# A change to a kernel

A Trainium2 kernel in raw Bass. Each change is traced through the code before it is run; then its result is given, and at the end why.

## The inputs

From the reference program:

~~~python
kernel_name = 'mk_xattn_seq_d2_seqx_r4_f3f353'
~~~

The reference program's inputs, by name, type and shape:

~~~text
x: float32 [8, 100, 512]
ctx_2048: float32 [8, 361, 512]
L0_xattn_w_q: float32 [512, 512]
L0_xattn_w_k: float32 [512, 512]
L0_xattn_w_v: float32 [512, 512]
L0_xattn_w_o: float32 [512, 512]
L0_xattn_alpha: float32 []
L1_xattn_ln1_scale: float32 [512]
L1_xattn_ln1_offset: float32 [512]
L1_xattn_wq1: float32 [512, 2048]
L1_xattn_bq1: float32 [2048]
L1_xattn_wk1: float32 [512, 2048]
L1_xattn_bk1: float32 [2048]
L1_xattn_wv1: float32 [512, 2048]
L1_xattn_bv1: float32 [2048]
L1_xattn_wo1: float32 [2048, 512]
L1_xattn_bo1: float32 [512]
L1_xattn_bias_k1: float32 [1, 1, 16, 128]
L1_xattn_bias_v1: float32 [1, 1, 16, 128]
L1_xattn_ln2_scale: float32 [512]
L1_xattn_ln2_offset: float32 [512]
L1_xattn_wq2: float32 [512, 2048]
L1_xattn_bq2: float32 [2048]
L1_xattn_wk2: float32 [512, 2048]
L1_xattn_bk2: float32 [2048]
L1_xattn_wv2: float32 [512, 2048]
L1_xattn_bv2: float32 [2048]
L1_xattn_wo2: float32 [2048, 512]
L1_xattn_bo2: float32 [512]
L1_xattn_bias_k2: float32 [1, 1, 16, 128]
L1_xattn_bias_v2: float32 [1, 1, 16, 128]
L1_xattn_ln_mlp_scale: float32 [512]
L1_xattn_ln_mlp_offset: float32 [512]
L1_xattn_w_fc1: float32 [512, 2048]
L1_xattn_b_fc1: float32 [2048]
L1_xattn_w_fc2: float32 [2048, 512]
L1_xattn_b_fc2: float32 [512]
~~~

## The kernel

This version passes the check below. Parts that the changes do not touch are left out, as marked.

~~~python
from contextlib import ExitStack
import numpy as np
import concourse.bass as bass
from concourse import mybir
F32 = mybir.dt.float32
F32R = mybir.dt.float32r
ACT = mybir.ActivationFunctionType
ALU = mybir.AluOpType
AX_X = mybir.AxisListType.X
P = 128
B, L, D = 8, 100, 512
S = 361
T = S + 1
H = 16
DC = D // P
HALVES = 2
TURNS = HALVES
NB = B // HALVES
N = NB * L
NQ = N // 2
CH = 121
CHUNKS = [(0, CH), (CH, CH), (2 * CH, T - 2 * CH)]
LAYERS = 2
FB = 16
EPS = 1e-5
HEAD_SCALE = float(P) ** -0.5
FULL_SCALE = float(D) ** -0.5
BQ, BK, BV, BIAS_K = range(4)
SCALE_COL, OFFSET_COL, RES_COL = range(3)
BLK = 125
SLOTS = 5
RING = SLOTS * L
BLOCKS = [(j * BLK, min(BLK, H * L - j * BLK)) for j in range(-(-H * L // BLK))]
UNITS = [(0, 1), (2, 3), (4, 5), (6, 7), (8, 9), (10, 11, 12)]
WIDE = 350
PT_STEP = BLK + 1
STEPS = [(k, b) for k in range(len(UNITS)) for b in range(NB)]
LATE = (2, 4)
ASIDE = (7, 12, 15)
PIECES = {
# ... lines 41 to 53 left out
PLACES = ["start"] + [(k, b, place) for k, b in STEPS for place in "amb"] + ["last turn", "last attend", "end"]
KINDS = "qkvo"
def pieces(place):
    return [(word[0], int(word[1:])) for word in PIECES.get(place, "").split()]
ORDER = [piece for place in PLACES for piece in pieces(place)]
W_AT = {piece: i for i, piece in enumerate(ORDER)}
OUTPUTS = {"q": 1, "k": DC, "v": 1, "o": DC}
R_AT = {piece: sum(OUTPUTS[kind] for kind, _ in ORDER[:i]) for i, piece in enumerate(ORDER)}
R_LAYER = sum(OUTPUTS[kind] for kind, _ in ORDER)
W_LAYER = len(ORDER)
WBUFS = 4
KEYS = 4
CTX_COLUMNS_AT = (5, 7, 9, 11)
CTX_ROWS_AT = (6, 8, 10, 12)
MEAN_AFTER, CENTRED_AFTER, SQUARED_AFTER, SQUARES_AFTER = 0, (1, 2), (2, 3), 3
ROOTS_AFTER, INVERTED_AFTER, SCALED_AFTER = 4, (6, 8), (10, 12)
STAGES = 2
TURNED = [(k, b, x) for k, b in STEPS for x in range(len(UNITS[k]))]
SCORED = sorted(TURNED, key=lambda at: (at[0], *((at[2], at[1]) if at[0] in LATE and at[1] < 2 else (2, at[1])), at[2]))
T_AT = {at: i for i, at in enumerate(TURNED)}
S_AT = {at: i for i, at in enumerate(SCORED)}
S_LAYER = len(S_AT)
PARTS = [2 if len(unit) == 2 else DC for unit in UNITS]
U_AT = {(k, b): sum(PARTS[kk] for kk, _ in STEPS[:i]) for i, (k, b) in enumerate(STEPS)}
U_LAYER = sum(PARTS[k] for k, _ in STEPS)
def made_in_order():
    def products(place):
        return [("y", R_AT[piece] + m) for piece in pieces(place) for m in range(OUTPUTS[piece[0]])]
    def attended(k, b):
        return [("u", U_AT[k, b] + part) for part in range(PARTS[k])]
    order, before = products("start"), []
    for k, b in STEPS:
        order += products((k, b, "a")) + products((k, b, "m")) + before + products((k, b, "b"))
        before = attended(k, b)
    return order + products("last turn") + products("last attend") + before + products("end")
MADE = made_in_order()
M_AT = {made: i for i, made in enumerate(MADE)}
MBUFS = 5
UNIT_OF = [next(k for k, unit in enumerate(UNITS) if sum(BLOCKS[unit[-1]]) >= (h + 1) * L) for h in range(H)]
def build(nc, xT_d, ctxT_d, ctx_d, l0w_d, alpha_d, head_w_d, cols_d, rows_d, norm_d, mlp_w_d, mlp_b_d, out_d):
    s0_d = nc.dram_tensor("s0_scratch", (H * N,), F32).ap()
    diff_d = nc.dram_tensor("diff_scratch", (LAYERS * H, P), F32).ap()
    dv_d = nc.dram_tensor("dv_scratch", (2, LAYERS * H * P), F32).ap()
    with ExitStack() as ctx:
        def sb(name, shape, dt=F32, stack=ctx):
            return stack.enter_context(nc.sbuf_tensor(name, shape, dt))
        def split(name, shape, stack=ctx):
            return sb(name + "_hi", shape, F32R, stack), sb(name + "_lo", shape, F32R, stack)
        def sem(name):
            return ctx.enter_context(nc.semaphore(name))
# ... lines 104 to 120 left out
        r_hi = sb("ctx_rows_hi", [P, NB * 3, D], F32R)
# ... lines 122 to 132 left out
        with ExitStack() as single:
# ... lines 134 to 136 left out
            with ExitStack() as batches:
                x1 = sb("x1", [P, DC, N], F32, batches)
                x1_hi, x1_lo = split("x1", [P, DC, N], batches)
                p0_hi, p0_lo = split("p0", [P, 2, 3, L], batches)
                u_rows = sb("u_rows", [P, 2, D], F32, batches)
                prob0 = sb("prob0", [P, 2, T], F32, batches)
                w0 = sb("w0", [P, DC, LAYERS * H], F32, batches)
            sb("l0w_space", [P, 4 * DC * D], F32, single)
            qk_hi, qk_lo = split("w_qk", [P, DC, D], single)
            vo_hi, vo_lo = split("w_vo", [P, DC, D], single)
# ... lines 147 to 171 left out
        aside_hi, aside_lo = split("aside", [P, N])
        with ExitStack() as before_layers:
            key_stage = sb("key_stage", [P, KEYS, D], F32, before_layers)
        w_hi, w_lo = zip(*[split(f"wbuf{j}", [P, D]) for j in range(WBUFS)])
        stage = [sb(f"stage{j}", [P, D]) for j in range(STAGES)]
        psum = ctx.enter_context(nc.psum_tensor("psum", [P, 8, 512], F32))
        bank = [psum[:, j, :] for j in range(8)]
        S_BANK, PT_BANK, M_BANK = 0, 2, 3
        def sems(names):
            return [sem(n) for n in names.split()]
        const_ready, const0, rows_clear = sems("const_ready const0 rows_clear")
        alpha_ld, cols_ld, mlp_b_ld = sems("alpha_ld cols_ld mlp_b_ld")
        x_ld = [sem(f"x_ld{j}") for j in range(2)]
# ... lines 185 to 187 left out
        l0w_ld = [sem(f"l0w_ld{j}") for j in range(2 * DC)]
        x_hi_s, x_lo_s, ct_hi_s, ct_lo_s, cr_hi_s, cr_lo_s = sems("x_hi_s x_lo_s ct_hi_s ct_lo_s cr_hi_s cr_lo_s")
        lw_mm, lw_hi, lw_lo, lq_mm, lq_hi, lq_lo, lr_mm, lr_hi, lr_done = sems(
            "lw_mm lw_hi lw_lo lq_mm lq_hi lq_lo lr_mm lr_hi lr_done")
        ls_mm, ls_max, ls_neg, ls_exp, ls_rcp, ls_norm = sems("ls_mm ls_max ls_neg ls_exp ls_rcp ls_norm")
        lp_mm, lp_hi, lp_lo, lu_mm, lu_copied, lt_mm, lu_hi, lu_lo = sems("lp_mm lp_hi lp_lo lu_mm lu_copied lt_mm lu_hi lu_lo")
        rows_ld, diff_s, diff_out, kw_s, kw_sum, w0_hi_s, w0_s, kdot_s, kdot_done, b0_mm, b0_s = sems(
            "rows_ld diff_s diff_out kw_s kw_sum w0_hi_s w0_s kdot_s kdot_done b0_mm b0_s")
# ... lines 196 to 210 left out
        def wait(eng, s, count):
            if count > 0:
                eng.wait_ge(s, count)
        def chunk(ap, c):
            return ap[:, c * P:(c + 1) * P]
        def attended(turn):
            return ((h_hi, h_lo), (x1_hi, x1_lo))[turn]
        def piece(n):
            return slice(n * NQ, (n + 1) * NQ)
        def batch(b):
            return slice(b * L, (b + 1) * L)
        def slot(h):
            return slice(h % SLOTS * L, (h % SLOTS + 1) * L)
        def columns(ap):
            return ap.rearrange("p (b q) -> p b q", q=L)
        def made_queries(h):
            if h in ASIDE:
                return columns(aside_hi[:, :]), columns(aside_lo[:, :])
            return a_hi[:, DC - 1, :, slot(h)], a_lo[:, DC - 1, :, slot(h)]
        def ring(f, rows):
            return slice(f % RING, f % RING + rows)
        def ring_parts(k):
            f0, f1 = BLOCKS[UNITS[k][0]][0], sum(BLOCKS[UNITS[k][-1]])
            turn = min(f1, (f0 // RING + 1) * RING)
            return [(0, turn - f0, ring(f0, turn - f0))] + [(turn - f0, f1 - f0, ring(turn, f1 - turn))] * (f1 > turn)
        def pt_columns(k, x):
            f0, rows = BLOCKS[UNITS[k][x]]
            start = f0 - BLOCKS[UNITS[k][0]][0]
            return slice(start, start + rows)
        def later_out(j, turn, m):
            n = (0, DC, 2 * DC)[j + turn] + m
            return n, bank[1 + n % 3][:, 0:N]
        def norm_at(half, l):
            return half * (LAYERS + 1) + l
        BETWEEN = norm_at(1, 0)
        def mean_of(j, n):
            return bank[5 + n if j == BETWEEN else n][:, 0:NQ]
        def var_of(j, n):
            return bank[5 + n][:, NQ:N] if j == BETWEEN else bank[2 + n][:, 0:NQ]
        def made_bank(kind, n):
            return bank[M_BANK + (M_AT[kind, n] + 2) % MBUFS]
        def n_pieces(j, n):
            return j * 2 + n + 1
        def n_chunks(j, n, c):
            return (j * 2 + n) * DC + c + 1
        def mlp_out(m):
            return bank[(2, 3, 4, 7)[m]][:, 0:N]
        block = ctx.enter_context(nc.Block())
        @block.sync
        def _(sp):
            def load_ctx_columns(use, b):
                sp.dma_start(c_in[:, :, b * T:(b + 1) * T], ctxT_d[use % TURNS * NB + b]).then_inc(ct_ld[b], 16)
            def load_ctx_rows(use, b):
                rows = ctx_d[use % TURNS * NB + b].rearrange("(t p) d -> p t d", p=CH)
                sp.dma_start(r_in[0:CH, 3 * b:3 * b + 3, :], rows).then_inc(cr_ld[b], 16)
            def load_stage(use, src):
                sp.dma_start(stage[use % STAGES][:, :], src).then_inc(stage_ld[use % STAGES], 16)
            def load_key_weights(i):
                wait(sp, kw_s, i - KEYS + 1)
                sp.dma_start(kb[:, i % KEYS, :], diff_d[i].partition_broadcast(P)).then_inc(kb_ld[i % KEYS], 16)
                sp.dma_start(key_stage[:, i % KEYS, :], head_w_d[i * 4 + KINDS.index("q")]).then_inc(kb_ld[i % KEYS], 16)
            sp.dma_start(xT[:, :, :], xT_d[0]).then_inc(x_ld[0], 16)
            load_ctx_columns(0, 0)
            load_ctx_rows(0, 0)
            sp.dma_start(rows_both[:, :, :, :], rows_d).then_inc(rows_ld, 16)
            sp.dma_start(cols[:, :, :], cols_d).then_inc(cols_ld, 16)
            sp.dma_start(norm_p[:, :, :, :], norm_d.rearrange("l p c k -> p l c k")).then_inc(norm_ld, 16)
            for b in range(1, NB):
                load_ctx_columns(0, b)
                load_ctx_rows(0, b)
            sp.wait_ge(diff_s, 1)
            sp.dma_start(diff_d, diff[:, 0, :]).then_inc(diff_out, 16)
            sp.wait_ge(dv_lo_s, 1)
            sp.dma_start(dv_d[0].rearrange("(h k) -> h k", k=P), dv_hi[:, :].bitcast(F32)).then_inc(dv_out, 16)
            sp.dma_start(dv_d[1].rearrange("(h k) -> h k", k=P), dv_lo[:, :].bitcast(F32)).then_inc(dv_out, 16)
            sp.wait_ge(diff_out, 16)
            for i in range(4):
                load_key_weights(i)
            sp.wait_ge(lw_mm, 8)
            sp.dma_start(x1[:, :, :], xT_d[1]).then_inc(x_ld[1], 16)
            sp.dma_start(alpha_col[:, :], alpha_d.partition_broadcast(P)).then_inc(alpha_ld, 16)
            sp.dma_start(mlp_b[:, :], mlp_b_d).then_inc(mlp_b_ld, 16)
            for i in range(4, 8):
                load_key_weights(i)
            for b in range(NB):
                sp.wait_ge(ls_mm, b + 1)
                load_ctx_columns(1, b)
                sp.wait_ge(lu_mm, b + 1)
                load_ctx_rows(1, b)
                load_key_weights(8 + 2 * b)
                load_key_weights(9 + 2 * b)
            for i in range(16, 25):
                load_key_weights(i)
            sp.wait_ge(lr_done, 2 * DC)
            sp.dma_start(out_d[1], xT[:, :, :]).then_inc(landed, 16)
            for i in range(25, LAYERS * H):
                load_key_weights(i)
            def load_weights(ph, i):
                kind, h = ORDER[i]
                wait(sp, stage_free, ph * W_LAYER + i - STAGES + 1)
                load_stage(ph * W_LAYER + i, head_w_d[((ph % LAYERS) * H + h) * 4 + KINDS.index(kind)])
# ... lines 312 to 369 left out
        def _(pool):
            def copy(out, in_):
                return nc.gpsimd.tensor_tensor(out, in_, zero_col[0:in_.shape[0], :].broadcast_to(tuple(in_.shape)), ALU.add)
# ... lines 373 to 377 left out
            def ctx_rows_lo(use, b):
                at = slice(3 * b, 3 * b + 3)
                pool.wait_ge(cr_hi_s, use * NB + b + 1)
                nc.gpsimd.tensor_tensor(r_lo[0:CH, at, :], r_in[0:CH, at, :], r_hi[0:CH, at, :].bitcast(F32),
                                        ALU.subtract).then_inc(cr_lo_s, 1)
            def key_diff():
                pool.wait_ge(rows_ld, 16)
                nc.gpsimd.tensor_tensor(diff[:, :, :], rows_both[:, :, 1, :], rows_both[:, :, 0, :], ALU.subtract)\
                  .then_inc(diff_s, 1)
                pool.wait_ge(diff_s, 1)
                copy(dv_hi[:, :], diff[:, 1, :]).then_inc(dv_hi_s, 1)
                pool.wait_ge(dv_hi_s, 1)
                nc.gpsimd.tensor_tensor(dv_lo[:, :], diff[:, 1, :], dv_hi[:, :].bitcast(F32), ALU.subtract)\
                  .then_inc(dv_lo_s, 1)
                pool.wait_ge(cols_ld, 16)
                nc.gpsimd.tensor_tensor(k_dot[:, :], cols[:, BIAS_K, :], cols[:, BK, :], ALU.subtract).then_inc(kdot_s, 1)
                pool.wait_ge(kdot_s, 1)
                nc.gpsimd.tensor_tensor(k_dot[:, :], k_dot[:, :], cols[:, BQ, :], ALU.mult).then_inc(kdot_done, 1)
            def key_weights(i):
                pool.wait_ge(kb_ld[i % KEYS], i // KEYS * 32 + 32)
                wait(pool, kw_sum, i - 1)
                nc.gpsimd.tensor_tensor(kw[:, i % 2, :, :], key_stage[:, i % KEYS, :].rearrange("p (c k) -> p c k", k=P),
                                        kb[:, i % KEYS, :].unsqueeze(1).broadcast_to((P, DC, P)), ALU.mult).then_inc(kw_s, 1)
            def split_weights(ph, i):
# ... lines 402 to 408 left out
                elif ph > 0:
                    user = ORDER[W_LAYER - WBUFS + i]
                    pool.wait_ge(y_mm, (ph - 1) * R_LAYER + R_AT[user] + OUTPUTS[user[0]])
                copy(hi, held).then_inc(w_hi_s, 1)
                pool.wait_ge(w_hi_s, ph * W_LAYER + i + 1)
                nc.gpsimd.tensor_tensor(lo, held, hi.bitcast(F32), ALU.subtract).then_inc(stage_free, 1)
            keys = iter(range(LAYERS * H))
            def some_key_weights(count):
                for _ in range(count):
                    key_weights(next(keys))
            key_diff()
            ctx_rows_lo(0, 0)
            ctx_rows_lo(0, 1)
            ctx_rows_lo(0, 2)
            some_key_weights(2)
            ctx_rows_lo(0, 3)
            some_key_weights(6)
            ctx_rows_lo(1, 0)
            some_key_weights(4)
            ctx_rows_lo(1, 1)
            some_key_weights(3)
            ctx_rows_lo(1, 2)
            some_key_weights(3)
            ctx_rows_lo(1, 3)
            some_key_weights(LAYERS * H - 18)
            for half in range(HALVES):
                for l in range(LAYERS):
                    ph = half * LAYERS + l
                    for i in range(W_LAYER):
                        if ph == 0 and i == WBUFS - 1:
                            pool.wait_ge(w0_s, LAYERS)
                            pool.wait_ge(dv_out, 32)
                            pool.wait_ge(lr_mm, 3 * DC)
                            nc.gpsimd.memset(dv3[:, :, :].bitcast(F32), 0.0).then_inc(rows_clear, 1)
                            nc.gpsimd.memset(pb3[:, :, :].bitcast(F32), 0.0).then_inc(rows_clear, 1)
                        split_weights(ph, i)
                pool.wait_ge(y_mm, ph * R_LAYER + R_AT["v", H - 1] + 1)
                def w1_low(k):
                    pool.wait_ge(w1_hi_s, half * FB + k + 1)
                    nc.gpsimd.tensor_tensor(w1_lo[:, k % 2, :], mlp_stage[k % 4][:, 0, :],
                                            w1_hi[:, k % 2, :].bitcast(F32), ALU.subtract).then_inc(w1_ready, 1)
# ... lines 450 to 465 left out
        def _(pe):
            def mm3(out, a_h, a_l, x_hi, x_lo, start=True, stop=True):
                pe.matmul(out, a_h, x_hi, start=start, stop=False)
                pe.matmul(out, a_h, x_lo, start=False, stop=False)
                return pe.matmul(out, a_l, x_hi, start=False, stop=stop)
            def product(out, a_h, a_l, x_hi, x_lo, before=lambda c: None):
                for c in range(DC):
                    before(c)
                    mm = mm3(out, a_h(c), a_l(c), x_hi(c), x_lo(c), start=(c == 0), stop=(c == DC - 1))
                return mm
            def key_bias():
                pe.wait_ge(kdot_done, 1)
                pe.wait_ge(lu_copied, TURNS * NB)
                for l in range(LAYERS):
                    mm = pe.matmul(bank[7][0:H, l:l + 1], k_dot[:, l * H:(l + 1) * H], mean_w[:, 0:1])
                mm.then_inc(b0_mm, 1)
            def single_head():
                for j in range(2):
                    for c in range(DC):
                        pe.wait_ge(l0w_ld[j * DC + c], 32)
                        for g in range(DC):
                            mm = pe.matmul(bank[j * DC + g], chunk(l0w[2 * j][:, c, :], g), l0w[2 * j + 1][:, c, :],
                                           start=(c == 0), stop=(c == DC - 1))
                            if c == DC - 1:
                                mm.then_inc(lw_mm, 1)
                def queries0():
                    pe.wait_ge(x_lo_s, 1)
                    pe.wait_ge(lw_lo, DC)
                    for m in range(DC):
                        product(bank[m][:, 0:N], lambda c: chunk(qk_hi[:, c, :], m), lambda c: chunk(qk_lo[:, c, :], m),
                                lambda c: h_hi[:, c, :], lambda c: h_lo[:, c, :]).then_inc(lq_mm, 1)
# ... lines 497 to 509 left out
                def scores0(g):
                    turn, b = divmod(g, NB)
                    pe.wait_ge(ct_lo_s, g + 1)
                    if turn == 1:
                        pe.wait_ge(lr_done, DC)
                    wait(pe, ls_exp, g - 1)
                    ctx_b = slice(b * T, (b + 1) * T)
                    product(bank[4 + g % 2][0:L, 0:T], lambda c: q2_hi[:, c, batch(b)], lambda c: q2_lo[:, c, batch(b)],
                            lambda c: c_hi[:, c, ctx_b], lambda c: c_lo[:, c, ctx_b]).then_inc(ls_mm, 1)
                def turn_probs0(g):
                    pe.wait_ge(ls_norm, g + 1)
                    wait(pe, lp_lo, g)
                    for t, (t0, rows) in enumerate(CHUNKS):
                        mm = pe.transpose(bank[6][0:rows, t * L:(t + 1) * L], prob0[0:L, g % 2, t0:t0 + rows], ident[0:L, 0:L])
                    mm.then_inc(lp_mm, 1)
                def attend0(g):
                    b = g % NB
                    pe.wait_ge(lp_lo, g + 1)
                    pe.wait_ge(cr_lo_s, g + 1)
                    wait(pe, lu_copied, g)
                    for t, (_, rows) in enumerate(CHUNKS):
                        mm = mm3(bank[7][0:L, :], p0_hi[0:rows, g % 2, t, :], p0_lo[0:rows, g % 2, t, :],
                                 r_hi[0:rows, 3 * b + t, :], r_lo[0:rows, 3 * b + t, :], start=(t == 0), stop=(t == 2))
                    mm.then_inc(lu_mm, 1)
                def turned(g):
                    pe.wait_ge(lu_copied, g + 1)
                    wait(pe, lu_lo, g)
                    for m in range(DC):
                        mm = pe.transpose(bank[0][:, m * L:(m + 1) * L], chunk(u_rows[0:L, g % 2, :], m), ident[0:L, 0:L])
                    mm.then_inc(lt_mm, 1)
                queries0()
                pe.wait_ge(lw_lo, 8)
                pe.wait_ge(lq_lo, DC)
                pe.wait_ge(const_ready, 3)
                scores0(0)
                scores0(1)
                for g in range(TURNS * NB):
                    turn, b = divmod(g, NB)
                    turn_probs0(g)
                    if b < 2:
# ... lines 550 to 584 left out
            def normed(j, n):
                return dict(x_hi=lambda c: h_hi[:, c, piece(n)], x_lo=lambda c: h_lo[:, c, piece(n)],
                            before=lambda c: pe.wait_ge(n_lo, n_chunks(j, n, c)))
# ... lines 588 to 605 left out
                def output(kind, h, m=0):
                    return free_bank("y", R_AT[kind, h] + m)[:, 0:N]
# ... lines 608 to 656 left out
                def run_pieces(place, start=0):
                    for kind, h in pieces(place)[start:]:
                        {"q": queries, "k": through_keys, "v": values, "o": project}[kind](h)
# ... lines 660 to 787 left out
        def _(act):
            def copy(out, in_):
                return nc.scalar.activation(out, in_, ACT.Copy)
            def ctx_columns_hi(use, b):
                ctx_b = slice(b * T, (b + 1) * T)
                act.wait_ge(ct_ld[b], use * 16 + 16)
                copy(c_hi[:, :, ctx_b], c_in[:, :, ctx_b]).then_inc(ct_hi_s, 1)
            def ctx_rows_hi(use, b):
                at = slice(3 * b, 3 * b + 3)
                act.wait_ge(cr_ld[b], use * 16 + 16)
                copy(r_hi[0:CH, at, :], r_in[0:CH, at, :]).then_inc(cr_hi_s, 1)
            def single_head():
                for j in range(2):
                    for c in range(DC):
                        act.dma_start(l0w[2 * j][:, c, :], l0w_d[2 * j, :, c, :]).then_inc(l0w_ld[j * DC + c], 16)
                        act.dma_start(l0w[2 * j + 1][:, c, :], l0w_d[2 * j + 1, :, c, :]).then_inc(l0w_ld[j * DC + c], 16)
                def weights_hi(j):
                    for g in range(j * DC, j * DC + DC):
                        act.wait_ge(lw_mm, g + 1)
                        copy((qk_hi, vo_hi)[j][:, g % DC, :], bank[g]).then_inc(lw_hi, 1)
                def queries0_hi(m):
                    act.wait_ge(lq_mm, m + 1)
                    copy(q2_hi[:, m, :], bank[m][:, 0:N]).then_inc(lq_hi, 1)
                def queries1_hi(m):
                    n, out = later_out(0, 0, m)
                    act.wait_ge(lr_mm, n + 1)
                    copy(q2_hi[:, m, :], out).then_inc(lr_hi, 1)
                def exp0(g):
                    act.wait_ge(ls_neg, g + 1)
                    wait(act, lp_mm, g - 1)
                    st = stats[0:L, g % 2, :]
                    nc.scalar.activation(prob0[0:L, g % 2, 1:T], bank[4 + g % 2][0:L, 1:T], ACT.Exp, bias=st[:, 1:2],
                                         scale=FULL_SCALE, accum_out=st[:, 2:3]).then_inc(ls_exp, 1)
                def probs0_hi(g):
                    act.wait_ge(lp_mm, g + 1)
                    wait(act, lu_mm, g - 1)
                    copy(p0_hi[0:CH, g % 2, :, :].rearrange("p t q -> p (t q)"), bank[6][0:CH, 0:3 * L]).then_inc(lp_hi, 1)
                def rows_of(g):
                    act.wait_ge(lu_mm, g + 1)
                    wait(act, lt_mm, g - 1)
                    copy(u_rows[0:L, g % 2, :], bank[7][0:L, :]).then_inc(lu_copied, 1)
                def turned_hi(g):
                    act.wait_ge(lt_mm, g + 1)
                    copy(attended(g // NB)[0][:, :, batch(g % NB)], bank[0][:, 0:DC * L].rearrange("p (m q) -> p m q", q=L))\
                        .then_inc(lu_hi, 1)
                act.wait_ge(x_ld[0], 16)
                copy(h_hi[:, :, :], xT[:, :, :]).then_inc(x_hi_s, 1)
                ctx_columns_hi(0, 0)
                ctx_rows_hi(0, 0)
                ctx_columns_hi(0, 1)
                weights_hi(0)
                ctx_rows_hi(0, 1)
                ctx_columns_hi(0, 2)
                weights_hi(1)
                queries0_hi(0)
                ctx_rows_hi(0, 2)
                queries0_hi(1)
                ctx_columns_hi(0, 3)
                queries0_hi(2)
                queries0_hi(3)
                ctx_rows_hi(0, 3)
                exp0(0)
                exp0(1)
                for g in range(TURNS * NB):
                    turn, b = divmod(g, NB)
                    probs0_hi(g)
                    if g == 0:
                        act.wait_ge(x_ld[1], 16)
                        copy(x1_hi[:, :, :], x1[:, :, :]).then_inc(x_hi_s, 1)
                    if b < 2:
                        exp0(g + 2)
                    elif turn == 0:
                        queries1_hi(b - 2)
                    if b > 0:
                        turned_hi(g - 1)
                    rows_of(g)
                    if g == 2:
                        ctx_columns_hi(1, 0)
                        ctx_rows_hi(1, 0)
                    if g == 3:
                        queries1_hi(2)
                        turned_hi(g)
                        ctx_columns_hi(1, 1)
                        queries1_hi(3)
                        ctx_rows_hi(1, 1)
                        exp0(4)
                        ctx_columns_hi(1, 2)
                        exp0(5)
                        ctx_columns_hi(1, 3)
                        ctx_rows_hi(1, 2)
                    if g == 4:
                        ctx_rows_hi(1, 3)
                turned_hi(7)
            def load_table(function):
                at = (ACT.Exp, ACT.Gelu, ACT.Sqrt).index(function)
                nc.scalar.activation(unused[:, at:at + 1], eps_col[:, :], function)
            def norm_squares(j, n):
                for c in range(DC):
                    act.wait_ge(n_cen, n_chunks(j, n, c))
                    nc.scalar.activation(sq[:, n, c, :], cen[:, n, c, :], ACT.Square).then_inc(n_sq, 1)
            def norm_roots(j):
                for n in range(2):
                    act.wait_ge(n_var, n_pieces(j, n))
                    nc.scalar.activation(var_of(j, n), var_of(j, n), ACT.Sqrt, bias=eps_col[:, :]).then_inc(n_sd, 1)
# ... lines 892 to 920 left out
                def bias_of(kind, h):
                    return cols[:, kind, l * H + h:l * H + h + 1]
                def queries_hi(h):
                    nc.scalar.activation(made_queries(h)[0], made("q", h), ACT.Identity, bias=bias_of(BQ, h))\
                        .then_inc(y_hi, 1)
# ... lines 926 to 929 left out
                def values_hi(h):
                    nc.scalar.activation(a_hi[:, 0, :, slot(h)], made("v", h), ACT.Identity, bias=bias_of(BV, h))\
                        .then_inc(y_hi, 1)
# ... lines 933 to 1073 left out
        def _(dve):
            sub = ALU.subtract
            def low(out, value, hi):
                return nc.vector.tensor_tensor(out, value, hi.bitcast(F32), sub)
            def low_biased(out, value, bias, hi):
                return nc.vector.scalar_tensor_tensor(out=out, in0=value, scalar=bias, in1=hi.bitcast(F32), op0=ALU.add,
                                                      op1=sub)
            def low_scaled(out, value, scale, hi):
                return nc.vector.scalar_tensor_tensor(out=out, in0=value, scalar=scale, in1=hi.bitcast(F32), op0=ALU.mult,
                                                      op1=sub)
            def ctx_columns_lo(use, b):
                dve.wait_ge(ct_hi_s, use * NB + b + 1)
                ctx_b = slice(b * T, (b + 1) * T)
                low(c_lo[:, :, ctx_b], c_in[:, :, ctx_b], c_hi[:, :, ctx_b]).then_inc(ct_lo_s, 1)
            def key_sums(i):
                dve.wait_ge(kw_s, i + 1)
                nc.vector.tensor_reduce(w0[:, :, i], kw[:, i % 2, :, :], AX_X, ALU.add).then_inc(kw_sum, 1)
            def key_parts():
                dve.wait_ge(kw_sum, LAYERS * H)
                nc.vector.tensor_copy(w0_hi[:, :, :], w0[:, :, :]).then_inc(w0_hi_s, 1)
                dve.wait_ge(w0_hi_s, 1)
                low(w0_lo[:, :, :], w0[:, :, :], w0_hi[:, :, :]).then_inc(w0_s, LAYERS)
            def single_head():
                def weights_lo(j):
                    for g in range(j * DC, j * DC + DC):
                        dve.wait_ge(lw_hi, g + 1)
                        low((qk_lo, vo_lo)[j][:, g % DC, :], bank[g], (qk_hi, vo_hi)[j][:, g % DC, :]).then_inc(lw_lo, 1)
                def queries0_lo(m):
                    dve.wait_ge(lq_hi, m + 1)
                    low(q2_lo[:, m, :], bank[m][:, 0:N], q2_hi[:, m, :]).then_inc(lq_lo, 1)
                def queries1_lo(m):
                    n, out = later_out(0, 0, m)
                    dve.wait_ge(lr_hi, n + 1)
                    low(q2_lo[:, m, :], out, q2_hi[:, m, :]).then_inc(lr_done, 1)
                def maxima0(g):
                    st = stats[0:L, g % 2, :]
                    dve.wait_ge(ls_mm, g + 1)
                    nc.vector.reduce_max(st[:, 0:1], bank[4 + g % 2][0:L, 1:T], AX_X).then_inc(ls_max, 1)
                    dve.wait_ge(ls_max, g + 1)
                    nc.vector.tensor_scalar(st[:, 1:2], st[:, 0:1], -FULL_SCALE, None, ALU.mult).then_inc(ls_neg, 1)
                def normalise0(g):
                    st = stats[0:L, g % 2, :]
                    p = prob0[0:L, g % 2, 1:T]
                    dve.wait_ge(ls_exp, g + 1)
                    nc.vector.reciprocal(st[:, 3:4], st[:, 2:3]).then_inc(ls_rcp, 1)
                    dve.wait_ge(ls_rcp, g + 1)
                    nc.vector.tensor_scalar(p, p, st[:, 3:4], None, ALU.mult).then_inc(ls_norm, 1)
                def probs0_lo(g):
                    dve.wait_ge(lp_hi, g + 1)
                    low(p0_lo[0:CH, g % 2, :, :].rearrange("p t q -> p (t q)"), bank[6][0:CH, 0:3 * L],
                        p0_hi[0:CH, g % 2, :, :].rearrange("p t q -> p (t q)")).then_inc(lp_lo, 1)
                def turned_lo(g):
                    u_hi, u_lo = attended(g // NB)
                    dve.wait_ge(lu_hi, g + 1)
                    low(u_lo[:, :, batch(g % NB)], bank[0][:, 0:DC * L].rearrange("p (m q) -> p m q", q=L),
                        u_hi[:, :, batch(g % NB)]).then_inc(lu_lo, 1)
                def residual(turn, m):
                    n, out = later_out(1, turn, m)
                    dve.wait_ge(lr_mm, n + 1)
                    nc.vector.scalar_tensor_tensor(out=xT[:, m, :], in0=out, scalar=alpha_col[:, 0:1],
                                                   in1=(xT, x1)[turn][:, m, :], op0=ALU.mult, op1=ALU.add)\
                        .then_inc(lr_done, 1)
                keys = iter(range(LAYERS * H))
                def some_key_sums(count):
                    for _ in range(count):
                        key_sums(next(keys))
                dve.wait_ge(x_hi_s, 1)
                low(h_lo[:, :, :], xT[:, :, :], h_hi[:, :, :]).then_inc(x_lo_s, 1)
                ctx_columns_lo(0, 0)
                ctx_columns_lo(0, 1)
                weights_lo(0)
                ctx_columns_lo(0, 2)
                weights_lo(1)
                queries0_lo(0)
                queries0_lo(1)
                ctx_columns_lo(0, 3)
                queries0_lo(2)
                queries0_lo(3)
                dve.wait_ge(lw_mm, 8)
                nc.vector.memset(prob0[:, :, 0:1], 0.0)
                maxima0(0)
                normalise0(0)
                maxima0(1)
                for g in range(TURNS * NB):
                    turn, b = divmod(g, NB)
                    if b < 2:
                        normalise0(g + 1)
                    probs0_lo(g)
                    if g == 0:
                        dve.wait_ge(x_hi_s, 2)
                        low(x1_lo[:, :, :], x1[:, :, :], x1_hi[:, :, :]).then_inc(x_lo_s, 1)
                    if b < 2:
                        maxima0(g + 2)
                        if b == 1:
# ... lines 1168 to 1171 left out
                        residual(0, b)
                    if b > 0:
                        turned_lo(g - 1)
                    if g < 3:
                        some_key_sums((2, 3, 3)[g])
                    if g == 2:
                        ctx_columns_lo(1, 0)
                    if g == 3:
                        queries1_lo(2)
                        turned_lo(g)
                        ctx_columns_lo(1, 1)
                        queries1_lo(3)
                        dve.wait_ge(alpha_ld, 16)
                        some_key_sums(3)
                        residual(0, 0)
                        maxima0(4)
                        normalise0(4)
                        residual(0, 1)
                        ctx_columns_lo(1, 2)
                        maxima0(5)
                        ctx_columns_lo(1, 3)
                        some_key_sums(2)
                    if 3 < g < 7:
                        some_key_sums(4)
                turned_lo(7)
                dve.wait_ge(landed, 16)
                for m in range(DC):
                    some_key_sums((2, 2, 2, 1)[m])
                    residual(1, m)
                key_parts()
            def norm_centre(j, x, n):
                dve.wait_ge(n_mean, n_pieces(j, n))
                for c in range(DC):
                    nc.vector.tensor_tensor(cen[:, n, c, :], x[:, c, piece(n)], mean_of(j, n), sub).then_inc(n_cen, 1)
            def norm_invert(j, n):
                dve.wait_ge(n_sd, n_pieces(j, n))
                nc.vector.reciprocal(var_of(j, n), var_of(j, n)).then_inc(n_rstd, 1)
# ... lines 1209 to 1236 left out
                def made(kind, h, m=0):
                    n = R_AT[kind, h] + m
                    return columns(made_bank("y", n)[:, 0:N])
                def hi_made(kind, h, m=0):
                    at = W_AT[kind, h]
                    dve.wait_ge(y_hi, ph * (R_LAYER - H * DC) + sum(OUTPUTS[x] for x, _ in ORDER[:at] if x != "o") + m + 1)
                def bias_of(kind, h):
                    return cols[:, kind, l * H + h:l * H + h + 1]
# ... lines 1245 to 1264 left out
                def run_pieces(place):
                    for kind, h in pieces(place):
                        {"q": queries_lo, "k": through_keys_lo, "v": values_lo, "o": add_output}[kind](h)
# ... lines 1268 to 1367 left out
                def gate_lo(fb):
                    dve.wait_ge(g_hi_s, half * FB + fb + 1)
                    low(g_lo[:, fb % 2, :], gelu[:, fb % 2, :], g_hi[:, fb % 2, :]).then_inc(g_lo_s, 1)
# ... lines 1371 to 1402 left out
def kernel(**inputs):
# ... lines 1404 to 1407 left out
    def rows(m):
        return np.moveaxis(m.reshape(m.shape[:-2] + (m.shape[-2] // P, P, m.shape[-1])), -3, -2)
    def head_cols(m):
        return rows(np.moveaxis(m.reshape(D, H, P), 1, 0)).reshape(H, P, D)
    def both(name):
        return np.stack([a[f"L1_xattn_{name}1"], a[f"L1_xattn_{name}2"]])
    def layer_w(i):
        w = {n: a[f"L1_xattn_{n}{i}"] for n in ("wq", "wk", "wv", "wo")}
        return np.stack([head_cols(w["wq"]), w["wk"].T.reshape(H, P, D), head_cols(w["wv"]), w["wo"].reshape(H, P, D)], 1)
    def norm_cols(*names):
        return np.stack([a[f"L1_xattn_{n}"].reshape(DC, P).T for n in names], 2)
# ... lines 1419 to 1440 left out
    for name, arr in arrays.items():
        feed[f"{name}_dram"] = np.ascontiguousarray(arr)
        args.append(nc.dram_tensor(f"{name}_dram", arr.shape, _mybir.dt.from_np(arr.dtype), kind="ExternalInput").ap())
    out = nc.dram_tensor("out_dram", (HALVES, P, DC, N), F32, kind="ExternalOutput").ap()
# ... lines 1445 to 1448 left out
~~~

## The check

Each version is built for the chip and then run in the instruction-level simulator with its race detector on. The run must end, and the outputs must be finite and agree with the reference within bounds. A version can fail by a data race, a semaphore race, a deadlock, NaN or inf, wrong values, a read of memory that it has not written, or a refusal by the build. The simulator fills memory that was never written with NaN and refuses most reads of bytes that still belong to an earlier tile.

## Change 1, to the kernel above

~~~diff
--- before.py
+++ after.py
@@ -139,8 +139,6 @@
                 x1_hi, x1_lo = split("x1", [P, DC, N], batches)
                 p0_hi, p0_lo = split("p0", [P, 2, 3, L], batches)
                 u_rows = sb("u_rows", [P, 2, D], F32, batches)
-                prob0 = sb("prob0", [P, 2, T], F32, batches)
-                w0 = sb("w0", [P, DC, LAYERS * H], F32, batches)
             sb("l0w_space", [P, 4 * DC * D], F32, single)
             qk_hi, qk_lo = split("w_qk", [P, DC, D], single)
             vo_hi, vo_lo = split("w_vo", [P, DC, D], single)
@@ -172,6 +170,9 @@
         aside_hi, aside_lo = split("aside", [P, N])
         with ExitStack() as before_layers:
             key_stage = sb("key_stage", [P, KEYS, D], F32, before_layers)
+            prob0 = sb("prob0", [P, 2, T], F32, before_layers)
+            sb("before_w0", [P, 2 * D - 2 * T], F32, before_layers)
+            w0 = sb("w0", [P, DC, LAYERS * H], F32, before_layers)
         w_hi, w_lo = zip(*[split(f"wbuf{j}", [P, D]) for j in range(WBUFS)])
         stage = [sb(f"stage{j}", [P, D]) for j in range(STAGES)]
         psum = ctx.enter_context(nc.psum_tensor("psum", [P, 8, 512], F32))
@@ -269,42 +270,60 @@
                 wait(sp, kw_s, i - KEYS + 1)
                 sp.dma_start(kb[:, i % KEYS, :], diff_d[i].partition_broadcast(P)).then_inc(kb_ld[i % KEYS], 16)
                 sp.dma_start(key_stage[:, i % KEYS, :], head_w_d[i * 4 + KINDS.index("q")]).then_inc(kb_ld[i % KEYS], 16)
+            sp.wait_ge(l0w_ld[0], 32)
             sp.dma_start(xT[:, :, :], xT_d[0]).then_inc(x_ld[0], 16)
-            load_ctx_columns(0, 0)
-            load_ctx_rows(0, 0)
             sp.dma_start(rows_both[:, :, :, :], rows_d).then_inc(rows_ld, 16)
             sp.dma_start(cols[:, :, :], cols_d).then_inc(cols_ld, 16)
             sp.dma_start(norm_p[:, :, :, :], norm_d.rearrange("l p c k -> p l c k")).then_inc(norm_ld, 16)
-            for b in range(1, NB):
-                load_ctx_columns(0, b)
-                load_ctx_rows(0, b)
+            sp.wait_ge(l0w_ld[DC - 1], 32)
+            load_ctx_columns(0, 0)
             sp.wait_ge(diff_s, 1)
             sp.dma_start(diff_d, diff[:, 0, :]).then_inc(diff_out, 16)
+            load_ctx_rows(0, 0)
+            load_ctx_columns(0, 1)
+            sp.wait_ge(diff_out, 16)
+            for i in range(4):
+                load_key_weights(i)
+            load_ctx_rows(0, 1)
+            load_ctx_columns(0, 2)
+            load_ctx_rows(0, 2)
+            load_ctx_columns(0, 3)
+            load_ctx_rows(0, 3)
             sp.wait_ge(dv_lo_s, 1)
             sp.dma_start(dv_d[0].rearrange("(h k) -> h k", k=P), dv_hi[:, :].bitcast(F32)).then_inc(dv_out, 16)
             sp.dma_start(dv_d[1].rearrange("(h k) -> h k", k=P), dv_lo[:, :].bitcast(F32)).then_inc(dv_out, 16)
-            sp.wait_ge(diff_out, 16)
-            for i in range(4):
+            for i in range(4, 8):
                 load_key_weights(i)
+            for b in range(2):
+                sp.wait_ge(ls_mm, b + 1)
+                load_ctx_columns(1, b)
             sp.wait_ge(lw_mm, 8)
             sp.dma_start(x1[:, :, :], xT_d[1]).then_inc(x_ld[1], 16)
             sp.dma_start(alpha_col[:, :], alpha_d.partition_broadcast(P)).then_inc(alpha_ld, 16)
             sp.dma_start(mlp_b[:, :], mlp_b_d).then_inc(mlp_b_ld, 16)
-            for i in range(4, 8):
-                load_key_weights(i)
-            for b in range(NB):
-                sp.wait_ge(ls_mm, b + 1)
-                load_ctx_columns(1, b)
-                sp.wait_ge(lu_mm, b + 1)
-                load_ctx_rows(1, b)
-                load_key_weights(8 + 2 * b)
-                load_key_weights(9 + 2 * b)
-            for i in range(16, 25):
-                load_key_weights(i)
+            keys = iter(range(8, LAYERS * H))
+            def some_key_weights(count):
+                for _ in range(count):
+                    load_key_weights(next(keys))
+            sp.wait_ge(ls_mm, 3)
+            load_ctx_columns(1, 2)
+            sp.wait_ge(lu_mm, 1)
+            load_ctx_rows(1, 0)
+            some_key_weights(2)
+            sp.wait_ge(ls_mm, 4)
+            load_ctx_columns(1, 3)
+            sp.wait_ge(lu_mm, 2)
+            load_ctx_rows(1, 1)
+            some_key_weights(3)
+            sp.wait_ge(lu_mm, 3)
+            load_ctx_rows(1, 2)
+            some_key_weights(3)
+            sp.wait_ge(lu_mm, 4)
+            load_ctx_rows(1, 3)
+            some_key_weights(13)
             sp.wait_ge(lr_done, 2 * DC)
             sp.dma_start(out_d[1], xT[:, :, :]).then_inc(landed, 16)
-            for i in range(25, LAYERS * H):
-                load_key_weights(i)
+            some_key_weights(3)
             def load_weights(ph, i):
                 kind, h = ORDER[i]
                 wait(sp, stage_free, ph * W_LAYER + i - STAGES + 1)
@@ -417,24 +436,28 @@
                 for _ in range(count):
                     key_weights(next(keys))
             key_diff()
+            some_key_weights(2)
             ctx_rows_lo(0, 0)
+            some_key_weights(2)
             ctx_rows_lo(0, 1)
+            some_key_weights(2)
             ctx_rows_lo(0, 2)
             some_key_weights(2)
             ctx_rows_lo(0, 3)
-            some_key_weights(6)
+            some_key_weights(8)
             ctx_rows_lo(1, 0)
             some_key_weights(4)
             ctx_rows_lo(1, 1)
-            some_key_weights(3)
             ctx_rows_lo(1, 2)
             some_key_weights(3)
             ctx_rows_lo(1, 3)
-            some_key_weights(LAYERS * H - 18)
+            some_key_weights(LAYERS * H - 23)
             for half in range(HALVES):
                 for l in range(LAYERS):
                     ph = half * LAYERS + l
                     for i in range(W_LAYER):
+                        if ph == 0 and i == WBUFS - 2:
+                            pool.wait_ge(lp_mm, TURNS * NB)
                         if ph == 0 and i == WBUFS - 1:
                             pool.wait_ge(w0_s, LAYERS)
                             pool.wait_ge(dv_out, 32)
@@ -480,14 +503,18 @@
                     mm = pe.matmul(bank[7][0:H, l:l + 1], k_dot[:, l * H:(l + 1) * H], mean_w[:, 0:1])
                 mm.then_inc(b0_mm, 1)
             def single_head():
-                for j in range(2):
+                for c in range(DC):
+                    pe.wait_ge(l0w_ld[c], 32)
+                    for g in range(DC):
+                        mm = pe.matmul(bank[g], chunk(l0w[0][:, c, :], g), l0w[1][:, c, :], start=(c == 0), stop=(c == DC - 1))
+                        if c == DC - 1:
+                            mm.then_inc(lw_mm, 1)
+                def value_weights(g):
                     for c in range(DC):
-                        pe.wait_ge(l0w_ld[j * DC + c], 32)
-                        for g in range(DC):
-                            mm = pe.matmul(bank[j * DC + g], chunk(l0w[2 * j][:, c, :], g), l0w[2 * j + 1][:, c, :],
-                                           start=(c == 0), stop=(c == DC - 1))
-                            if c == DC - 1:
-                                mm.then_inc(lw_mm, 1)
+                        pe.wait_ge(l0w_ld[DC + c], 32)
+                        mm = pe.matmul(bank[DC + g], chunk(l0w[2][:, c, :], g), l0w[3][:, c, :], start=(c == 0),
+                                       stop=(c == DC - 1))
+                    mm.then_inc(lw_mm, 1)
                 def queries0():
                     pe.wait_ge(x_lo_s, 1)
                     pe.wait_ge(lw_lo, DC)
@@ -513,11 +540,15 @@
                     if turn == 1:
                         pe.wait_ge(lr_done, DC)
                     wait(pe, ls_exp, g - 1)
+                    if g < 2:
+                        pe.wait_ge(lw_lo, DC + g + 1)
                     ctx_b = slice(b * T, (b + 1) * T)
                     product(bank[4 + g % 2][0:L, 0:T], lambda c: q2_hi[:, c, batch(b)], lambda c: q2_lo[:, c, batch(b)],
                             lambda c: c_hi[:, c, ctx_b], lambda c: c_lo[:, c, ctx_b]).then_inc(ls_mm, 1)
                 def turn_probs0(g):
                     pe.wait_ge(ls_norm, g + 1)
+                    if g == 0:
+                        pe.wait_ge(lw_lo, DC + 3)
                     wait(pe, lp_lo, g)
                     for t, (t0, rows) in enumerate(CHUNKS):
                         mm = pe.transpose(bank[6][0:rows, t * L:(t + 1) * L], prob0[0:L, g % 2, t0:t0 + rows], ident[0:L, 0:L])
@@ -526,6 +557,8 @@
                     b = g % NB
                     pe.wait_ge(lp_lo, g + 1)
                     pe.wait_ge(cr_lo_s, g + 1)
+                    if g == 0:
+                        pe.wait_ge(lw_lo, 2 * DC)
                     wait(pe, lu_copied, g)
                     for t, (_, rows) in enumerate(CHUNKS):
                         mm = mm3(bank[7][0:L, :], p0_hi[0:rows, g % 2, t, :], p0_lo[0:rows, g % 2, t, :],
@@ -537,12 +570,15 @@
                     for m in range(DC):
                         mm = pe.transpose(bank[0][:, m * L:(m + 1) * L], chunk(u_rows[0:L, g % 2, :], m), ident[0:L, 0:L])
                     mm.then_inc(lt_mm, 1)
+                value_weights(0)
                 queries0()
-                pe.wait_ge(lw_lo, 8)
+                value_weights(1)
                 pe.wait_ge(lq_lo, DC)
                 pe.wait_ge(const_ready, 3)
                 scores0(0)
                 scores0(1)
+                value_weights(2)
+                value_weights(3)
                 for g in range(TURNS * NB):
                     turn, b = divmod(g, NB)
                     turn_probs0(g)
@@ -801,10 +837,9 @@
                     for c in range(DC):
                         act.dma_start(l0w[2 * j][:, c, :], l0w_d[2 * j, :, c, :]).then_inc(l0w_ld[j * DC + c], 16)
                         act.dma_start(l0w[2 * j + 1][:, c, :], l0w_d[2 * j + 1, :, c, :]).then_inc(l0w_ld[j * DC + c], 16)
-                def weights_hi(j):
-                    for g in range(j * DC, j * DC + DC):
-                        act.wait_ge(lw_mm, g + 1)
-                        copy((qk_hi, vo_hi)[j][:, g % DC, :], bank[g]).then_inc(lw_hi, 1)
+                def weights_hi(j, g):
+                    act.wait_ge(lw_mm, j * DC + g + 1)
+                    copy((qk_hi, vo_hi)[j][:, g, :], bank[j * DC + g]).then_inc(lw_hi, 1)
                 def queries0_hi(m):
                     act.wait_ge(lq_mm, m + 1)
                     copy(q2_hi[:, m, :], bank[m][:, 0:N]).then_inc(lq_hi, 1)
@@ -833,27 +868,28 @@
                 act.wait_ge(x_ld[0], 16)
                 copy(h_hi[:, :, :], xT[:, :, :]).then_inc(x_hi_s, 1)
                 ctx_columns_hi(0, 0)
+                for g in range(DC):
+                    weights_hi(0, g)
                 ctx_rows_hi(0, 0)
+                weights_hi(1, 0)
                 ctx_columns_hi(0, 1)
-                weights_hi(0)
+                queries0_hi(0)
+                queries0_hi(1)
                 ctx_rows_hi(0, 1)
+                queries0_hi(2)
                 ctx_columns_hi(0, 2)
-                weights_hi(1)
-                queries0_hi(0)
+                queries0_hi(3)
                 ctx_rows_hi(0, 2)
-                queries0_hi(1)
+                weights_hi(1, 1)
                 ctx_columns_hi(0, 3)
-                queries0_hi(2)
-                queries0_hi(3)
-                ctx_rows_hi(0, 3)
                 exp0(0)
                 exp0(1)
+                weights_hi(1, 2)
+                ctx_rows_hi(0, 3)
+                weights_hi(1, 3)
                 for g in range(TURNS * NB):
                     turn, b = divmod(g, NB)
                     probs0_hi(g)
-                    if g == 0:
-                        act.wait_ge(x_ld[1], 16)
-                        copy(x1_hi[:, :, :], x1[:, :, :]).then_inc(x_hi_s, 1)
                     if b < 2:
                         exp0(g + 2)
                     elif turn == 0:
@@ -861,21 +897,25 @@
                     if b > 0:
                         turned_hi(g - 1)
                     rows_of(g)
+                    if g == 1:
+                        act.wait_ge(x_ld[1], 16)
+                        copy(x1_hi[:, :, :], x1[:, :, :]).then_inc(x_hi_s, 1)
+                        ctx_columns_hi(1, 0)
                     if g == 2:
-                        ctx_columns_hi(1, 0)
+                        ctx_columns_hi(1, 1)
                         ctx_rows_hi(1, 0)
                     if g == 3:
+                        ctx_columns_hi(1, 2)
                         queries1_hi(2)
                         turned_hi(g)
-                        ctx_columns_hi(1, 1)
+                        ctx_rows_hi(1, 1)
                         queries1_hi(3)
-                        ctx_rows_hi(1, 1)
                         exp0(4)
-                        ctx_columns_hi(1, 2)
                         exp0(5)
+                    if g == 4:
                         ctx_columns_hi(1, 3)
                         ctx_rows_hi(1, 2)
-                    if g == 4:
+                    if g == 5:
                         ctx_rows_hi(1, 3)
                 turned_hi(7)
             def load_table(function):
@@ -1094,10 +1134,9 @@
                 dve.wait_ge(w0_hi_s, 1)
                 low(w0_lo[:, :, :], w0[:, :, :], w0_hi[:, :, :]).then_inc(w0_s, LAYERS)
             def single_head():
-                def weights_lo(j):
-                    for g in range(j * DC, j * DC + DC):
-                        dve.wait_ge(lw_hi, g + 1)
-                        low((qk_lo, vo_lo)[j][:, g % DC, :], bank[g], (qk_hi, vo_hi)[j][:, g % DC, :]).then_inc(lw_lo, 1)
+                def weights_lo(j, g):
+                    dve.wait_ge(lw_hi, j * DC + g + 1)
+                    low((qk_lo, vo_lo)[j][:, g, :], bank[j * DC + g], (qk_hi, vo_hi)[j][:, g, :]).then_inc(lw_lo, 1)
                 def queries0_lo(m):
                     dve.wait_ge(lq_hi, m + 1)
                     low(q2_lo[:, m, :], bank[m][:, 0:N], q2_hi[:, m, :]).then_inc(lq_lo, 1)
@@ -1139,29 +1178,34 @@
                         key_sums(next(keys))
                 dve.wait_ge(x_hi_s, 1)
                 low(h_lo[:, :, :], xT[:, :, :], h_hi[:, :, :]).then_inc(x_lo_s, 1)
+                nc.vector.memset(prob0[:, :, 0:1], 0.0)
                 ctx_columns_lo(0, 0)
+                for g in range(DC):
+                    weights_lo(0, g)
+                some_key_sums(2)
+                weights_lo(1, 0)
                 ctx_columns_lo(0, 1)
-                weights_lo(0)
+                queries0_lo(0)
+                some_key_sums(1)
+                queries0_lo(1)
+                some_key_sums(2)
+                queries0_lo(2)
                 ctx_columns_lo(0, 2)
-                weights_lo(1)
-                queries0_lo(0)
-                queries0_lo(1)
+                queries0_lo(3)
+                some_key_sums(2)
+                weights_lo(1, 1)
+                maxima0(0)
                 ctx_columns_lo(0, 3)
-                queries0_lo(2)
-                queries0_lo(3)
-                dve.wait_ge(lw_mm, 8)
-                nc.vector.memset(prob0[:, :, 0:1], 0.0)
-                maxima0(0)
                 normalise0(0)
                 maxima0(1)
+                weights_lo(1, 2)
+                some_key_sums(1)
+                weights_lo(1, 3)
                 for g in range(TURNS * NB):
                     turn, b = divmod(g, NB)
                     if b < 2:
                         normalise0(g + 1)
                     probs0_lo(g)
-                    if g == 0:
-                        dve.wait_ge(x_hi_s, 2)
-                        low(x1_lo[:, :, :], x1[:, :, :], x1_hi[:, :, :]).then_inc(x_lo_s, 1)
                     if b < 2:
                         maxima0(g + 2)
                         if b == 1:
@@ -1172,31 +1216,34 @@
                         residual(0, b)
                     if b > 0:
                         turned_lo(g - 1)
+                    if g == 1:
+                        dve.wait_ge(x_hi_s, 2)
+                        low(x1_lo[:, :, :], x1[:, :, :], x1_hi[:, :, :]).then_inc(x_lo_s, 1)
+                        ctx_columns_lo(1, 0)
                     if g < 3:
                         some_key_sums((2, 3, 3)[g])
                     if g == 2:
-                        ctx_columns_lo(1, 0)
+                        ctx_columns_lo(1, 1)
                     if g == 3:
+                        ctx_columns_lo(1, 2)
                         queries1_lo(2)
                         turned_lo(g)
-                        ctx_columns_lo(1, 1)
                         queries1_lo(3)
                         dve.wait_ge(alpha_ld, 16)
-                        some_key_sums(3)
+                        some_key_sums(4)
                         residual(0, 0)
                         maxima0(4)
                         normalise0(4)
                         residual(0, 1)
-                        ctx_columns_lo(1, 2)
                         maxima0(5)
+                    if g == 4:
                         ctx_columns_lo(1, 3)
-                        some_key_sums(2)
                     if 3 < g < 7:
-                        some_key_sums(4)
+                        some_key_sums(3)
                 turned_lo(7)
                 dve.wait_ge(landed, 16)
                 for m in range(DC):
-                    some_key_sums((2, 2, 2, 1)[m])
+                    some_key_sums((1, 1, 1, 0)[m])
                     residual(1, m)
                 key_parts()
             def norm_centre(j, x, n):
~~~

### Trace

1. Hunks in order.
   - `prob0` and `w0` leave `batches`. They join `before_layers` behind `key_stage`, with a filler `before_w0` between them, so they lie under the `wbuf` tensors.
   - SP: two waits on `l0w_ld`; the orders of context, key-weight and `x1` loads are rearranged.
   - Pool: key weights are regrouped around `ctx_rows_lo`; a new wait `lp_mm` 8 stands before weight piece 2.
   - PE: the value half of the weight product becomes `value_weights(g)` on banks 4 to 7, with new `lw_lo` waits.
   - ACT and DVE: `weights_hi/lo(j, g)` go one bank at a time; contexts, `x1` and key sums move.

2. Layout of the moved tensors. `key_stage` is 4*512*4 = 8192 bytes, which equals `wbuf0` and `wbuf1`, hi and lo. `prob0` is 2*362*4 = 2896 and the filler is 300*4 = 1200, together 4096, which is `wbuf2`. `w0` is 4*32*4 = 512 bytes, at the start of `wbuf3_hi`. Even if tensors are padded by some tens of bytes, `prob0` stays within `wbuf2` and `w0` starts inside `wbuf3_hi`. The total of 12800 is below the 16384 of the four buffers, so `stage` is untouched and no peak grows.

3. Can the weight split overwrite live `prob0` or `w0`? Piece 2 stands behind `pool.wait_ge(lp_mm, TURNS * NB)`, that is 8, the last transpose reading `prob0`; that transpose itself waited on `ls_norm`, after `exp0` and the memset on DVE. Piece 3 stands behind `pool.wait_ge(w0_s, LAYERS)`, raised by the last read of `w0`. Both waits precede `split_weights(ph, i)`. Part of `split_weights` is left out; its buffer index is taken as rotating over `WBUFS`.

4. Does early `prob0` or `w0` use hit `l0w`? They are no longer under `l0w_space`, so the removed DVE wait on `lw_mm` 8 is not needed for the memset. What remains in `batches` is `x1` (6400 bytes), its parts (12800), `p0` (4800) and `u_rows` (4096), 28096 of 32768. These may lie on `l0w`, which `value_weights(3)` reads. ACT writes `p0_hi` only after `weights_hi(1, 3)`, which waits `lw_mm` 8; DVE writes `p0_lo` after `lp_hi`; `x1` is loaded after `sp.wait_ge(lw_mm, 8)`; `u_rows` follows `lu_mm`. The aliases are ordered.

5. PSUM banks. `value_weights(0)` takes bank 4 and gives `lw_mm` 5. `queries0` takes banks 0 to 3 after `lw_lo` 4. `value_weights(1)` takes bank 5, giving 6. `scores0(0)` reuses bank 4: `pe.wait_ge(lw_lo, DC + g + 1)` is 5, the DVE read of bank 4. `scores0(1)` waits 6. Banks 6 and 7 get counts 7 and 8; `turn_probs0(0)` waits 7 and `attend0(0)` waits 8. ACT and DVE both keep the order (0,0..3),(1,0..3), so each count names one bank. The last wait also stands for the removed `pe.wait_ge(lw_lo, 8)` that later users of `vo` needed. Each value group begins with `start=(c == 0)` in its own bank.

6. Context counts. ACT's columns run (0,0..3), then (1,0) at g=1, (1,1) at 2, (1,2) at 3, (1,3) at 4; DVE matches. `scores0(7)` at g=5 needs `ct_lo_s` 8, reached at g=4. Rows are (1,0) at g=2, (1,1) at 3, (1,2) at 4, (1,3) at 5; Pool takes the same order. `attend0(7)` needs 8, supplied after g=5. Reloading `c_in` waits `ls_mm` b+1, which implies `ct_lo_s` b+1, so its readers ended. Reloading `r_in` waits `lu_mm` b+1, implying `cr_lo_s` b+1. The new values overwrite `c_hi` and `r_hi` only after those loads.

7. Key totals. SP: 0..7, then 2+3+3+13+3 = 24, making 32. Pool: 2+2+2+2+8+4+3+9 = 32. DVE: 2+1+2+2+1 = 8 before the loop, 2+3+3 = 16 in all, 4 at g=3 makes 20, three times 3 makes 29, and (1,1,1,0) makes 32. All agree.

8. Can the first trips lock? DVE's first two sums need keys 0 and 1; SP loads 0..3 after `diff_out`, without engine results beyond `diff_s`. Sum 2 needs Pool past `ctx_rows_lo(0, 0)`, which ACT feeds after `weights_hi(0, g)`. Sum 4 needs `ctx_rows_hi(0, 1)`, after `queries0_hi(1)`, which waits only on PE. Sums 5 and 6 need `ctx_rows_hi(0, 2)`, after `queries0_hi(3)`. Pool's `kw_sum` waits i-1 are met: kw6 needs 5, and sums 0..4 have run. Sum 7 needs key 7, behind `kw_s` 4. `weights_hi(1, 2)` follows `exp0(1)`, whose `ls_neg` 2 DVE gave in `maxima0(1)` just before. No cycle here.

9. Can the loop lock? At g=0 sums 8 and 9 need SP past `ls_mm` 3 and `lu_mm` 1; DVE has already done `probs0_lo(0)` and `maxima0(2)`, so PE reaches `attend0(0)`. Pool needs `ctx_rows_lo(0, 3)`, issued by ACT before `weights_hi(1, 3)`. At g=1 keys 10..12 need `ls_mm` 4 and `lu_mm` 2, before the sums. At g=2 13..15 need `lu_mm` 3. At g=3 16..19 need `lu_mm` 4 and `ctx_rows_hi(1, 0)` from g=2. At g=4 20..22 need `ctx_rows_hi(1, 2)`, behind only `rows_of(4)` and columns. At g=5 23..25 need `ctx_rows_hi(1, 3)`, after `rows_of(5)`. At g=6 SP's batch ends at 28, exactly the last sum there; SP then waits `lr_done` 8, given at g=7. Keys 29..31 follow.

10. Moved `x1`. ACT copies it after `rows_of(1)`, needing `lu_mm` 2; DVE then raises `x_lo_s` to 2 at g=1. The PE user of that count is in left-out lines. ACT and DVE consume the first `queries1` at g=2, which is consistent; if PE asked for it before `attend0(1)` it would block, but no printed line shows that.

11. SP's `l0w_ld` waits: ACT issues those DMAs as its first instructions, each pair adding 32, with no dependency on SP. They close.

12. Weighing. No fault was found. The riskiest new access is the Pool write of `wbuf2` over `prob0`, closed by `pool.wait_ge(lp_mm, TURNS * NB)`; the left-out PE order around `queries1` remains the residual doubt. The forecast is that the version should pass.

Verdict before the run: it passes the check (chance of passing: 86 in 100).

### Result

The version passed the check. It also gave the right result on a Trainium2 chip.

## Why change 1 passed

A near version deadlocked:

~~~text
DeadlockException: Deadlock detected!
simulate(): machine quiescent with 10 timeline(s) still parked — deadlock:
  Core 0: PL waits for SP, SP waits for DVE, DVE waits for PL.
  Core 0: PL is stuck at I-1060 (EventSemaphore, just before kernel.py:418): kb_ld0 (Sem165) is 224 and must be >= 256. SP I-175 (DMACopy, kernel.py:271) would add 16, but comes 1 instruction after I-173, where SP is stuck; 1 more instruction would add to it.
  Core 0: SP is stuck at I-173 (DMACopy, kernel.py:325): lr_done (Sem139) is 7 and must be >= 8. DVE I-20720 (TensorScalarPtr, kernel.py:1172) would add 1, but comes 2 instructions after I-20716, where DVE is stuck; 4 more instructions would add to it.
[cut]
~~~

From that version to this one:

~~~diff
--- before.py
+++ after.py
@@ -321,8 +321,8 @@
             sp.wait_ge(lu_mm, 4)
             load_ctx_rows(1, 3)
-            some_key_weights(12)
+            some_key_weights(13)
             sp.wait_ge(lr_done, 2 * DC)
             sp.dma_start(out_d[1], xT[:, :, :]).then_inc(landed, 16)
-            some_key_weights(4)
+            some_key_weights(3)
             def load_weights(ph, i):
                 kind, h = ORDER[i]
~~~

The place that could most easily have broken is the ring SP to Pool to DVE to SP through the key weights. The code's counts decide it: every key summed on DVE before `residual(0, 3)` must be loaded before SP parks at `sp.wait_ge(lr_done, 2 * DC)`, since that residual gives the eighth `lr_done`.

DVE sums 8 keys before the loop, (2, 3, 3) at g = 0 to 2, 4 at g = 3 and 3 at each of g = 4 to 6. That is 29, keys 0 to 28, before the residual at g = 7. SP loads 8 + 2 + 3 + 3 + 13 = 29 before its wait. `some_key_weights(13)` therefore just covers them.

The near version had 12, so SP had loaded keys 0 to 27. Key 28 is in slot 0: Pool waits for 28 // 4 * 32 + 32 = 256, and `kb_ld0` is 224, the seven loads of keys 0 to 24. SP is stuck with `lr_done` at 7: four from `queries1_lo` and three from `residual(0, 0)` to `residual(0, 2)`. DVE waits for Pool, likely in `key_sums(28)`, whose index matches. The message gives that ring; moving one load across the wait cuts it.

On the chip, this version gave the right result.

The trace in hindsight. Step 9 decided it: "SP's batch ends at 28, exactly the last sum there" is the margin that the near version lacked, and step 7's totals of 32 recount.

Step 8 is false in "Sums 5 and 6 need `ctx_rows_hi(0, 2)`": Pool makes keys 4 and 5 before `ctx_rows_lo(0, 2)`, so only sum 6 does.

Step 9 is false in "behind only `rows_of(4)` and columns": `probs0_hi(4)` and `exp0(6)` also stand ahead on ACT. DVE issues `maxima0(6)` before those sums, so no cycle follows. Step 9 also names the wrong engine in "`ctx_rows_lo(0, 3)`, issued by ACT": Pool issues that itself, and what ACT issues before `weights_hi(1, 3)` is the `ctx_rows_hi(0, 3)` that it waits for.

Step 10 rested on left-out PE lines, and step 3 assumed the buffer rotation in the partly left-out `split_weights`; the pass settles both doubts for this version in the simulator.

To carry over. When loads are regrouped around a wait on a consumer's progress, count the items that the consumer takes before giving the awaited increment, and compare that with the loads issued before the wait.
